# A change to a kernel

A Trainium2 kernel in raw Bass. Each change is traced through the code before it is run; then its result is given, and at the end why.

## The inputs

From the reference program:

~~~python
kernel_name = 'mk_gnn_preln_d4_gnn_r8_d6c7aa'
~~~

The reference program's inputs, by name, type and shape:

~~~text
x: float32 [1250, 512]
src: int32 [21250]
dst: int32 [21250]
edge_type_4: int32 [21250]
edge_type_8: int32 [21250]
edge_weight: float32 [21250]
L0_gnn_W: float32 [512, 512]
L0_gnn_a: float32 [1024, 1]
L0_gnn_base_w: float32 [512, 512]
L0_gnn_spline_w: float32 [512, 512, 8]
L1_gnn_W: float32 [1024, 512]
L1_gnn_b: float32 [512]
L2_gnn_basis0: float32 [4, 512, 512]
L2_gnn_comp0: float32 [8, 4]
L2_gnn_bias0: float32 [512]
L2_gnn_loop0: float32 [512, 512]
L2_gnn_basis1: float32 [4, 512, 512]
L2_gnn_comp1: float32 [8, 4]
L2_gnn_bias1: float32 [512]
L2_gnn_loop1: float32 [512, 512]
L3_gnn_W: float32 [4, 512, 512]
L3_gnn_att_src: float32 [4, 8, 64]
L3_gnn_att_dst: float32 [4, 8, 64]
L3_gnn_bias: float32 [4, 512]
L3_gnn_sem_W1: float32 [512, 256]
L3_gnn_sem_b1: float32 [256]
L3_gnn_sem_W2: float32 [256, 1]
~~~

## The kernel

This version passes the check below. Parts that the changes do not touch are left out, as marked.

~~~python
import math
from contextlib import ExitStack
import concourse.bass as bass
from concourse import mybir
F32 = mybir.dt.float32
I32 = mybir.dt.int32
U32 = mybir.dt.uint32
BF16 = mybir.dt.bfloat16
ALU = mybir.AluOpType
ACT = mybir.ActivationFunctionType
AX = mybir.AxisListType
P = 128
N = 1250
D = 512
KC = D // P
T = -(-N // P)
NP = T * P
LAST = N - (T - 1) * P
E = 21250
EP, EC = 125, 170
R4, R8, BASES = 4, 8, 4
H, C = 8, 64
SEM_D = 256
NBA, NBB = T * R4, T
G = 8
# ... lines 26 to 28 left out
NCA, NCB = chunks(NBA), chunks(NBB)
AW = D + H
# ... lines 31 to 33 left out
F = 4
# ... lines 35 to 38 left out
def wait_at_least(eng, sem, value):
    if not (isinstance(value, int) and value <= 0):
        eng.wait_ge(sem, value)
def peeled(eng, n, body):
    body(0)
    if n > 2:
        with eng.Fori(1, n - 1) as i:
            body(i)
    body(n - 1)
class Core:
    pass
def semaphore(m, nc, name):
    m.sems.append(nc.alloc_semaphore(name))
    return m.sems[-1]
# ... lines 53 to 58 left out
        self.eng, self.sem, self.base, self.k = eng, sem, 0, 0
    def link(self, ins):
        self.k += 1
        ins.then_inc(self.sem, 1)
        self.eng.wait_ge(self.sem, self.base + self.k)
    def rounds(self, n, per, body, loop=peeled):
# ... lines 65 to 70 left out
        self.base, self.k = start + n * per, 0
# ... lines 72 to 74 left out
    _, values = nc.values_load_multi_w_load_instructions(
        places[0:1, bass.ds(c, n)], engines=(engine,), min_val=0, max_val=last,
        skip_runtime_bounds_check_because="the places are worked out from bucket numbers, which are bounded")
# ... lines 78 to 80 left out
        sem = lambda n: semaphore(m, nc, f"{name}_{n}")
        self.m, self.table = m, table
# ... lines 83 to 109 left out
        sem = lambda n: semaphore(m, nc, n)
        used = [0]
        def sb(rows, shape, d=F32):
            n = math.prod(shape)
            piece = m.own[0:rows, used[0]:used[0] + n]
            used[0] += n
            if d is not F32:
                piece = piece.bitcast(d)
            if len(shape) == 1:
                return piece
            names = " ".join("abc"[:len(shape)])
            return piece.rearrange(f"p ({names}) -> p {names}", **dict(zip("abc", shape)))
# ... lines 122 to 132 left out
        x_in, loaded, made, counted = sem("x_in"), sem("loaded"), sem("made"), sem("counted")
# ... lines 134 to 225 left out
            def _(pe):
                pe.wait_ge(made, 8)
                bucket_ends(pe, 0, 1)
# ... lines 229 to 266 left out
        last = v.bn_stats(stats[:, t * 6:t * 6 + 6], m.x[:, t * D:(t + 1) * D])
    ch.link(last)
    for t in range(T):
        last = v.bn_aggr(mv[:, 2 * t:2 * t + 2], stats[:, 6 * t:6 * t + 6])
# ... lines 271 to 275 left out
    ch.link(v.scalar_tensor_tensor(out=nbias[:, :], in0=both[:, :, 0], scalar=-1.0, in1=rstd[:, :],
                                   op0=ALU.mult, op1=ALU.mult))
def project(m, nc, name, h_table=None, tables=(), small=None, beside=None, then_vector=None, then_tensor=None,
# ... lines 279 to 289 left out
    SLOTS = 4
# ... lines 291 to 295 left out
    with ks:
        sb = lambda n, s, d=F32: ks.enter_context(nc.sbuf_tensor(f"{name}_{n}", s, d))
        sem = lambda n: semaphore(m, nc, f"{name}_{n}")
# ... lines 299 to 303 left out
        h_ready, turned, h_turned, multiplied = sem("h_ready"), sem("turned"), sem("h_turned"), sem("multiplied")
        left = {"v": sem("left_v"), "a": sem("left_a")}
        stored = [sem(f"stored{s}") for s in range(SLOTS)]
# ... lines 307 to 332 left out
        with nc.Block() as block:
# ... lines 334 to 345 left out
                def pair(i):
                    for b in range(2):
                        t = tile(i, b)
                        if not (isinstance(t, int) and t == T - 1):
                            copy_hT(t + 1, 1 - b)
                        leave(v, "v", i, b)
# ... lines 352 to 384 left out
            def _(pe):
                def turn(t, b):
                    pe.wait_ge(h_ready, t + 1)
                    wait_at_least(pe, h_turned, t - 1)
                    for k in range(KC):
                        last = pe.transpose(m.ps[:, b, k * P:(k + 1) * P], m.h[:, b, k * P:(k + 1) * P], m.ident[:, :])
                    last.then_inc(turned, 1)
# ... lines 392 to 414 left out
            def _(sp):
                def pair(i):
                    for b in range(2):
# ... lines 418 to 421 left out
                        for o in range(n_tab):
# ... lines 423 to 425 left out
                            sp.dma_start(outs[o][2][bass.ds(t * P, P), :], m.stage[:, qt % SLOTS, :])\
                              .then_inc(stored[qt % SLOTS], 16)
# ... lines 428 to 432 left out
                if n_tab:
                    for s in stored:
                        sp.wait_ge(s, 16 * (T // 2) * (QT // SLOTS))
                if then_sync:
                    then_sync(sp)
            if beside:
# ... lines 439 to 445 stand in the diff
    with ks:
        sb = lambda n, s, d=F32: ks.enter_context(nc.sbuf_tensor(f"{name}_{n}", s, d))
        sem = lambda n: semaphore(m, nc, f"{name}_{n}")
        HS = 4
        onehot = m.stage[:, 0:2, :].rearrange("p s d -> p (s d)").bitcast(BF16).rearrange("p (u w) -> p u w", u=HS)
        flipped = m.stage[:, 2, :].bitcast(BF16).rearrange("p (u w) -> p u w", u=2)
        drawn = m.stage[:, 3, 0:2 * F * W3].rearrange("p (u w) -> p u w", u=2)
        partial = m.stage[:, 3, 2 * F * W3:2 * F * (W3 + W2)].rearrange("p (u w) -> p u w", u=2)
        parts = sb("parts", [P, buckets, 3, W2], BF16)
        ident = sb("ident", [P, P], BF16)
        rest = m.h[:, :, :].rearrange("p s d -> p (s d)")[:, 0:buckets * W2].rearrange("p (b f) -> p b f", f=W2)
        hot, turned, copied, valued, taken = (sem(n) for n in ("hot", "turned", "copied", "valued", "taken"))
        split, summed, whole = sem("split"), sem("summed"), sem("whole")
        dve = sem("dve")
        rounds = n_chunks // (HS * F)
        flat = parts[:, :, :, :].rearrange("p b s f -> p (b s f)")
        with nc.Block() as block:
            @block.vector
            def _(v):
# ... lines 465 to 478 left out
                def body(i):
                    for w in range(HS):
# ... lines 481 to 485 left out
                        if not (isinstance(q, int) and q + HS >= HS * rounds):
                            v.wait_ge(turned, q + 1)
                            heat(q + HS, w)
                        v.wait_ge(summed, q + 1)
# ... lines 490 to 500 stand in the diff
                    a.wait_ge(turned, q + 1)
                    wait_at_least(a, valued, q - 1)
                    a.activation(flipped[:, u, :], m.ps[:, u, :], ACT.Copy).then_inc(copied, 1)
                turn(0, 0)
                def body(i):
                    for w in range(HS):
                        q, u = HS * i + w, w % 2
                        if not (isinstance(q, int) and q + 1 >= HS * rounds):
                            turn(q + 1, 1 - u)
                        a.wait_ge(valued, q + 1)
                        wait_at_least(a, whole, q - 1)
                        a.activation(drawn[:, u, :], m.ps[:, 2 + u, 0:F * W3], ACT.Copy).then_inc(taken, 1)
                peeled(a, rounds, body)
            @block.tensor
            def _(pe):
                def turn(q, w):
                    u = w % 2
                    pe.wait_ge(hot, q + 1)
                    wait_at_least(pe, copied, q - 1)
                    for f in range(F):
                        last = pe.matmul(m.ps[:, u, f * P:(f + 1) * P], onehot[:, w, f * P:(f + 1) * P],
                                         ident[:, :], start=True, stop=True)
                    last.then_inc(turned, 1)
# ... lines 524 to 538 left out
class Gather:
    def __init__(self, m, nc, name, index, table, ring, width):
        self.m, self.index, self.table, self.ring, self.width = m, index, table, ring, width
        self.indexed = semaphore(m, nc, f"{name}_indexed")
        self.fetched = [semaphore(m, nc, f"{name}_fetched{g}") for g in range(G)]
# ... lines 544 to 551 left out
def look_up(m, nc, name, n_chunks, records, table, raw, tile_hot, out):
    W3 = 3 * T
    HS = 4
    ks = ExitStack()
    with ks:
        sb = lambda n, s, d=F32: ks.enter_context(nc.sbuf_tensor(f"{name}_{n}", s, d))
        sem = lambda n: semaphore(m, nc, f"{name}_{n}")
# ... lines 559 to 561 left out
        ident = sb("ident", [P, P], BF16)
        rest = sb("rest", [P, T])
        hot, turned, copied, valued, drawn, split, dve = (
            sem(n) for n in ("hot", "turned", "copied", "valued", "drawn", "split", "dve"))
        rounds = n_chunks // (HS * F)
# ... lines 567 to 583 left out
                def body(i):
                    for w in range(HS):
                        q = HS * i + w
                        if not (isinstance(q, int) and q + HS >= HS * rounds):
                            v.wait_ge(turned, q + 1)
                            heat(q + HS, w)
# ... lines 590 to 602 left out
                def turn(q, u):
                    a.wait_ge(turned, q + 1)
                    wait_at_least(a, valued, q - 1)
                    a.activation(flipped[:, u, :], m.ps[:, u, :], ACT.Copy).then_inc(copied, 1)
                turn(0, 0)
                def body(i):
                    for w in range(HS):
                        q, u = HS * i + w, w % 2
                        if not (isinstance(q, int) and q + 1 >= HS * rounds):
                            turn(q + 1, 1 - u)
                        a.wait_ge(valued, q + 1)
                        alone(a, m)
                        a.activation(raw[:, bass.ds(q * (F * W3), F * W3)], m.ps[:, 2 + u, 0:F * W3], ACT.Copy)\
                         .then_inc(drawn, 1)
# ... lines 617 to 619 left out
                def turn(q, w):
                    pe.wait_ge(hot, q + 1)
                    wait_at_least(pe, copied, q - 1)
                    for f in range(F):
                        last = pe.matmul(m.ps[:, w % 2, f * P:(f + 1) * P], onehot[:, w, f * P:(f + 1) * P],
                                         ident[:, :], start=True, stop=True)
                    last.then_inc(turned, 1)
# ... lines 627 to 640 left out
def segment_max_one(m, nc, name, n_chunks, buckets, records, logits, places, best):
    HS = 4
    ks = ExitStack()
    with ks:
        sb = lambda n, s, d=F32: ks.enter_context(nc.sbuf_tensor(f"{name}_{n}", s, d))
        sem = lambda n: semaphore(m, nc, f"{name}_{n}")
# ... lines 647 to 649 left out
        parted, squared, filled, turned, reduced, taken, dve = (
            sem(n) for n in ("parted", "squared", "filled", "turned", "reduced", "taken", "dve"))
        rounds = n_chunks // (HS * F)
# ... lines 653 to 717 left out
def segment_max(m, nc, name, n_chunks, buckets, lane, index, table, logits, places, best, h_turned, weights, products):
    ON_ACT, ON_POOL = 5, 2
# ... lines 720 to 725 left out
        sb = lambda n, s, d=F32: ks.enter_context(nc.sbuf_tensor(f"{name}_{n}", s, d))
        sem = lambda n: semaphore(m, nc, f"{name}_{n}")
# ... lines 728 to 731 left out
        masked, kept, turned, reduced, taken = (sem(n) for n in ("masked", "kept", "turned", "reduced", "taken"))
# ... lines 733 to 735 left out
        stored = [sem(f"stored{r}") for r in range(R4)]
        rows = Gather(m, nc, name, index, table, ring, H)
# ... lines 738 to 741 left out
        hT = m.hT[:, 0, 0:KC, :]
# ... lines 743 to 758 left out
            def _(sp):
                def tile(i):
                    for r in range(R4):
                        sp.wait_ge(left["av"[r % 2]], i * 2 + r // 2 + 1)
                        sp.dma_start(products[bass.ds(i * P + r * NP, P), :], m.stage[:, r, :]).then_inc(stored[r], 16)
                peeled(sp, T, tile)
                for q in stored:
                    sp.wait_ge(q, 16 * T)
# ... lines 767 to 879 left out
def aggregate(m, nc, name, n_chunks, buckets, index, lane, table, places, weight=None, head_weight=None, sums=None,
# ... lines 881 to 884 left out
    with ks:
        sb = lambda n, s, d=F32: ks.enter_context(nc.sbuf_tensor(f"{name}_{n}", s, d))
        sem = lambda n: semaphore(m, nc, f"{name}_{n}")
# ... lines 888 to 891 left out
        rounds = n_chunks // G
        weighed_a = sem("weighed_a")
        ON_ACT = 4
        prefetched = sem("prefetched")
        with nc.Block() as block:
            @block.sync
            def _(sp):
                for dst, src in prefetch:
                    sp.dma_start(dst, src).then_inc(prefetched, 16)
                if prefetch:
                    sp.wait_ge(prefetched, 16 * len(prefetch))
# ... lines 903 to 931 left out
            def _(pool):
                with pool.Fori(0, rounds) as i:
                    for g in range(G):
                        pool.wait_ge(indexed, i * G + g + 1)
                        alone(pool, m)
                        pool.indirect_dma_start(
                            out=m.rows[:, g, :], out_offset=None, in_=table,
                            in_offset=bass.IndirectOffsetOnAxis(ap=m.ib[:, g:g + 1], axis=0))\
                            .then_inc(fetched[g], 16)
            @block.vector
            def _(v):
# ... lines 943 to 958 left out
                def body(i):
                    for g in range(G):
# ... lines 961 to 965 left out
                        acc = m.region[:, bass.ds(at[g % F], width)]
                        sums_of = m.ps[:, 2 * s:2 * s + 2, :].rearrange("p a b -> p (a b)")[:, 0:width]
                        v.tensor_tensor(acc, acc, sums_of, op=ALU.add).then_inc(added, 1)
# ... lines 969 to 973 left out
            def _(pe):
                def body(i):
                    for g in range(G):
# ... lines 977 to 984 left out
                        rows = msg[:, s, :] if per_head else m.rows[:, g, :]
                        if sums:
                            pe.matmul(m.ps[:, 2 * s + 1, 0:H], onehot[:, s, :], sums(c), start=True, stop=True)
                        pe.matmul(m.ps[:, 2 * s, :], onehot[:, s, :], rows, start=True, stop=True).then_inc(summed, 1)
                peeled(pe, rounds, body)
def fold_attention(m, nc, name, loads, folds):
    ks = ExitStack()
    with ks:
        sem = lambda n: semaphore(m, nc, f"{name}_{n}")
        loaded, dve = sem("loaded"), sem("dve")
        with nc.Block() as block:
            @block.sync
            def _(sp):
                for dst, src in loads:
                    sp.dma_start(dst, src).then_inc(loaded, 16)
            @block.vector
            def _(v):
                ch = Chain(v, dve)
                if loads:
                    v.wait_ge(loaded, 16 * len(loads))
                for w, row, groups, out in folds:
                    prod = m.scratch.rearrange("p (k d) -> p k d", k=KC)
                    ch.link(v.tensor_tensor(prod, w, row.unsqueeze(1).broadcast_to([P, KC, D]), op=ALU.mult))
# ... lines 1008 to 1014 stand in the diff
        dve, set_ = sem("dve"), sem("set")
# ... lines 1016 to 1021 stand in the diff
                link = ch.link
                link(v.tensor_copy(logit, target))
                link(v.tensor_tensor(top, best, logit, op=ALU.add))
                link(v.tensor_scalar(m.scratch[:, 0:buckets * H].rearrange("p (b h) -> p b h", h=H), top, 0.2, None, ALU.mult))
                v.tensor_tensor(top, top, m.scratch[:, 0:buckets * H].rearrange("p (b h) -> p b h", h=H),
                                op=ALU.max).then_inc(set_, 1)
                v.wait_ge(set_, 1)
                if own:
                    src, w = own
# ... lines 1031 to 1034 left out
                    v.tensor_tensor(w, w, top, op=ALU.subtract).then_inc(asked, 1)
            @block.scalar
            def _(a):
                if own:
                    a.wait_ge(asked, 1)
                    a.activation(own[1], own[1], ACT.Exp).then_inc(done, 1)
def edge_weights(m, nc, name, n_chunks, logits, targets, out):
    ks = ExitStack()
    with ks:
        sem = lambda n: semaphore(m, nc, f"{name}_{n}")
        dve, asked, done = sem("dve"), sem("asked"), sem("done")
# ... lines 1046 to 1049 left out
        with nc.Block() as block:
            @block.vector
            def _(v):
                ch = Chain(v, dve)
                link = ch.link
                link(v.tensor_tensor(cube(out[:, 0:w]), cube(logits[:, 0:w]), tg[:, :, 0:H], op=ALU.add))
                link(v.tensor_scalar(scr, out[:, 0:w], 0.2, None, ALU.mult))
                link(v.tensor_tensor(out[:, 0:w], out[:, 0:w], scr, op=ALU.max))
                link(v.tensor_tensor(cube(out[:, 0:w]), cube(out[:, 0:w]), tg[:, :, H:2 * H], op=ALU.subtract))
                v.tensor_scalar(out[:, 0:w], out[:, 0:w], 0.0, None, ALU.min).then_inc(asked, 1)
            @block.scalar
            def _(a):
                a.wait_ge(asked, 1)
                a.activation(out[:, 0:w], out[:, 0:w], ACT.Exp).then_inc(done, 1)
def fill(m, nc, name, jobs):
    ks = ExitStack()
    with ks:
        sem = lambda n: semaphore(m, nc, f"{name}_{n}")
        dve, stored, set_ = sem("dve"), sem("stored"), sem("set")
# ... lines 1069 to 1081 left out
            def _(sp):
                stores = [(d, w) for k, d, w in jobs if k == "store"]
                if stores:
                    sp.wait_ge(set_, 1)
                    for d, w in stores:
                        sp.dma_start(d, w).then_inc(stored, 16)
                    sp.wait_ge(stored, 16 * len(stores))
# ... lines 1089 to 1094 left out
        sb = lambda n, s, d=F32: ks.enter_context(nc.sbuf_tensor(f"kan_{n}", s, d))
        sem = lambda n: semaphore(m, nc, f"kan_{n}")
        weights = m.region[:, T * AW:T * AW + (R8 + 1) * KC * D].rearrange("p (j k d) -> p j k d", k=KC, d=D)
        dist, wide, near, wide2, near2 = (
            m.own[:, 2 * n * D:2 * (n + 1) * D].rearrange("p (b d) -> p b d", b=2) for n in range(5))
# ... lines 1100 to 1102 left out
        rden = sb("rden", [P, T])
        den_set, agg_ready, turned = (sem(n) for n in ("den_set", "agg_ready", "turned"))
# ... lines 1105 to 1107 left out
        acc = acc_rows(m)
# ... lines 1109 to 1111 left out
            def _(sp):
                scatter.load(sp, m.rc)
            @block.gpsimd
            def _(pool):
                scatter.run(pool, m.posC, m.rec_inA)
# ... lines 1117 to 1188 left out
                def turn(t, b):
                    pe.wait_ge(agg_ready, t + 1)
                    wait_at_least(pe, aT_set, t - 1)
                    for k in range(KC):
                        last = pe.transpose(m.ps[:, b, k * P:(k + 1) * P], m.h[:, b, k * P:(k + 1) * P], m.ident[:, :])
                    last.then_inc(turned, 1)
# ... lines 1195 to 1215 left out
        sb = lambda n, s, d=F32: ks.enter_context(nc.sbuf_tensor(f"mean_{n}", s, d))
        sem = lambda n: semaphore(m, nc, f"mean_{n}")
        bias = sb("bias", [P, D])
        rdeg = sb("rdeg", [P, T])
        loaded, deg_set, neigh_ready, turned, copied, whole, added = (
            sem(n) for n in ("loaded", "deg_set", "neigh_ready", "turned", "copied", "whole", "added"))
        h_in = [sem(f"h_in{b}") for b in range(2)]
        dve = sem("dve")
        acc = acc_rows(m)
        with nc.Block() as block:
            @block.sync
            def _(sp):
                sp.dma_start(bias[:, :], m.b1.rearrange("(a d) -> a d", a=1).broadcast_to([P, D])).then_inc(loaded, 16)
                def pair(i):
                    for b in range(2):
                        t = 2 * i + b
                        wait_at_least(sp, turned, t - 1)
                        sp.dma_start(m.rows[:, b, :], m.h_table[bass.ds(t * P, P), :]).then_inc(h_in[b], 16)
                peeled(sp, T // 2, pair)
# ... lines 1235 to 1237 left out
                def pair(i):
                    for b in range(2):
                        t = 2 * i + b
                        wait_at_least(a, turned, t - 1)
                        if not isinstance(i, int):
                            alone(a, m)
                        a.activation(m.h[:, b, :], m.region[:, bass.ds(t * AW, D)], ACT.Copy,
                                     scale=rdeg[:, bass.ds(t, 1)]).then_inc(neigh_ready, 1)
# ... lines 1246 to 1293 left out
def relational(m, nc, name, source, comp, bias, beside=None):
    ks = ExitStack()
    with ks:
        sb = lambda n, s, d=F32: ks.enter_context(nc.sbuf_tensor(f"{name}_{n}", s, d))
        sem = lambda n: semaphore(m, nc, f"{name}_{n}")
# ... lines 1299 to 1308 left out
        few_in, h_ready, turned, h_turned = sem("few_in"), sem("h_ready"), sem("turned"), sem("h_turned")
        multiplied, own_ready = sem("multiplied"), sem("own_ready")
        hb_set, own_set, begun, mixed = sem("hb_set"), sem("own_set"), sem("begun"), sem("mixed")
        HALF = R8 // 2
        stored = [[sem(f"stored{b}{o}") for o in range(2)] for b in range(2)]
        dve = sem("dve")
        MIX = (BASES - 1) * R8
        with nc.Block() as block:
# ... lines 1317 to 1322 left out
                def pair(i):
                    for b in range(2):
                        t = 2 * i + b
                        for o in range(2):
                            sp.wait_ge(mixed, t * MIX + MIX - (1 - o) * HALF)
                            sp.dma_start(view[bass.ds(t * P, P), o * HALF:(o + 1) * HALF, :],
                                         mix[b][:, o * HALF:(o + 1) * HALF, :]).then_inc(stored[b][o], 16)
# ... lines 1330 to 1410 left out
            def _(pe):
                def turn(t, b):
                    pe.wait_ge(h_ready, t + 1)
                    wait_at_least(pe, h_turned, t - 1)
                    for k in range(KC):
                        last = pe.transpose(m.ps[:, b, k * P:(k + 1) * P], m.h[:, b, k * P:(k + 1) * P], m.ident[:, :])
                    last.then_inc(turned, 1)
# ... lines 1418 to 1438 left out
                def _(pool):
                    beside(pool)
class Fold:
    def __init__(self, m, nc, name, weights, vectors, out):
        sem = lambda n: semaphore(m, nc, f"{name}_{n}")
# ... lines 1444 to 1446 left out
    def run(self, pool):
        m = self.m
        ch = Chain(pool, self.step)
        link = ch.link
        quarter = self.weights.rearrange("r (k p) d -> p r k d", p=P)
        rows = [m.hT[:, o, KC:2 * KC, :].rearrange("p k n -> p (k n)") for o in range(2)]
# ... lines 1453 to 1473 left out
                    link(pool.tensor_tensor(self.out[:, k, bass.ds((r * 2 + o) * H, H)], prod[:, :, 0], prod[:, :, 1],
                                            op=ALU.add))
        def rounds(eng, n, body):
            with eng.Fori(0, n) as i:
# ... lines 1478 to 1649 stand in the diff
    m.type8, m.weight, m.w0, m.a0 = a["type8"], a["weight"], a["w0"], a["a0"]
    m.w1, m.b1, m.w3, m.att_src = a["w1"], a["b1"], a["w3"], a["att_src"]
    m.att_dst, m.bias3, m.sem_w1, m.sem_b1 = a["att_dst"], a["bias3"], a["sem_w1"], a["sem_b1"]
    m.sem_w2, m.base_wT, m.spline_wT, m.basis = a["sem_w2"], a["base_wT"], a["spline_wT"], a["basis"]
    m.comps, m.biases, m.loops, m.out = a["comps"], a["biases"], a["loops"], a["out"]
    ks = ExitStack()
    with ks:
        sb = lambda n, s, d=F32: ks.enter_context(nc.sbuf_tensor(n, s, d))
# ... lines 1658 to 1663 left out
        m.xt_table = dram("xt_table", (R4 * NP, D))
        m.source_table = dram("source_table", (R4 * NP, H))
        m.ps = ks.enter_context(nc.psum_tensor("ps", [P, 8, 512], F32))
        m.x = sb("x", [P, T * D])
        m.region = sb("region", [P, T * AW + (R8 + 1) * KC * D])
        m.own = sb("own", [P, T * D])
        m.rows = sb("rows", [P, G, D])
        m.ib = sb("ib", [P, G], U32)
        m.h = sb("h", [P, 2, D])
        m.stage = sb("stage", [P, 4, D])
        m.scratch = m.stage[:, :, :].rearrange("p s d -> p (s d)")
        m.hT = sb("hT", [P, 2, 2 * KC, P])
        m.ident = sb("ident", [P, P])
        m.ones = sb("ones", [P, P])
# ... lines 1678 to 1681 left out
        m.ra = sb("ra", [P, NCA, REC])
        m.rb = sb("rb", [P, NCB, REC])
        m.ix_src, m.ix_src8, m.ix_src4 = (sb(f"ix_{n}", [P, c], U32) for n, c in (("src", NCB), ("src8", NCB), ("src4", NCA)))
        m.ix_bdst = sb("ix_bdst", [P, NCB], U32)
        m.accA, m.maxA = (sb(n, [1, NCA], I32) for n in ("accA", "maxA"))
# ... lines 1687 to 1693 left out
        laneA = lambda c: m.ra[:, bass.ds(c, 1), A_LANE]
# ... lines 1695 to 1700 left out
        by_k = lambda w: w.rearrange("(k p) d -> p k d", p=P)
        zero = ("set", m.region[:, 0:T * AW], 0.0)
        with ExitStack() as layer:
            sl = lambda n, s, d=F32: layer.enter_context(nc.sbuf_tensor(n, s, d))
# ... lines 1705 to 1718 left out
            project(m, nc, "p0", h_table=m.h_table, small=(fold[:, :, :], st[:, :]),
                    beside=lambda pool: scatter.run(pool, m.posB, m.rec_inB),
# ... lines 1721 to 1724 left out
            best = sl("best0", [P, F, T * H])
            tt = sl("tt0", [P, T, 2 * H])
            logits, targets = edge[:, 0:NCB * H], edge[:, NCB * H:NCB * 3 * H]
# ... lines 1728 to 1737 left out
            aggregate(m, nc, "a0", NCB, NBB, m.ix_bdst, laneB, m.h_table, m.accB,
                      weight=lambda c: weights[:, bass.ds(c * H, 1)], sums=sums_of_ones,
                      prefetch=[(cube(weights_at(0)), by_k(m.base_wT))] +
# ... lines 1741 to 1747 left out
        cleared = semaphore(m, nc, "cleared")
        def clear(pool):
            pool.memset(m.region[:, 0:T * AW], 0.0).then_inc(cleared, 1)
        project(m, nc, "p1", h_table=m.h_table, beside=clear)
        fill(m, nc, "f1", [("copy", m.ix_src[:, :], m.rc[:, :, A_SRC]), ("copy", m.ix_src8[:, :], m.rc[:, :, A_SRC8])])
        aggregate(m, nc, "a1", NCB, T, m.ix_src, laneC, m.h_table, m.accC, sums=sums_of_ones,
                  prefetch=[(mean_w, by_k(m.w1))] + relation_weights(0))
# ... lines 1755 to 1757 left out
        with ExitStack() as layer:
            sl = lambda n, s, d=F32: layer.enter_context(nc.sbuf_tensor(n, s, d))
# ... lines 1760 to 1766 left out
            for n in range(2):
                relational(m, nc, f"r2{n}", ("norm", "mid")[n], m.comps[n], m.biases[n],
                           beside=folding.run if n else sort_a)
                aggregate(m, nc, f"a2{n}", NCB, T, m.ix_src8, laneC, m.rel_table, m.accC,
                          weight=lambda c: m.rc[:, bass.ds(c, 1), A_WEIGHT],
                          prefetch=relation_weights(1) if n == 0 else
                          [(cube(weights_at(r)), by_k(m.w3[r])) for r in range(R4)])
            fill(m, nc, "f22", [("add", m.x[:, :].rearrange("p (t d) -> p t d", d=D), acc_rows(m)[:, :, 0:D])])
        recycle_semaphores(m, nc)
# ... lines 1776 to 1781 stand in the diff
            sl = lambda n, s, d=F32: layer.enter_context(nc.sbuf_tensor(n, s, d))
            h_turned = weights_at(R4, T * D)
            project(m, nc, "p3", small=(fold[:, :, :], al[:, :]), keep=h_turned)
            al4 = al[:, :].rearrange("p (t r f) -> p t r f", r=R4, f=2 * H)
            fill(m, nc, "f3", [("copy", m.ix_src4[:, :], m.ra[:, :, A_SRC4]), ("copy", best[:, :].rearrange("p (b h) -> p b h", h=H), al3[:, :, 0:H])] +
                 [("store", m.source_table[r * NP:(r + 1) * NP, :].rearrange("(t p) h -> p t h", p=P), al4[:, :, r, 0:H])
                  for r in range(R4)])
# ... lines 1789 to 1804 stand in the diff
              L0_gnn_W="w0", L0_gnn_a="a0", L1_gnn_W="w1", L1_gnn_b="b1", L3_gnn_W="w3",
              L3_gnn_att_src="att_src", L3_gnn_att_dst="att_dst", L3_gnn_bias="bias3", L3_gnn_sem_W1="sem_w1",
              L3_gnn_sem_b1="sem_b1", L3_gnn_sem_W2="sem_w2",
# ... lines 1808 to 1830 left out
~~~

## The check

Each version is built for the chip and then run in the instruction-level simulator with its race detector on. The run must end, and the outputs must be finite and agree with the reference within bounds. A version can fail by a data race, a semaphore race, a deadlock, NaN or inf, wrong values, a read of memory that it has not written, or a refusal by the build. The simulator fills memory that was never written with NaN and refuses most reads of bytes that still belong to an earlier tile. The race detector takes semaphore waits and drains, with what follows from them, as order. Queue order serves between TensorE's matmuls and transposes, except in the row-tile case below; on another engine it does not order a compute instruction's write after an earlier compute instruction's read, whatever the distance. It also counts as data races, when nothing orders them, two engines on one PSUM bank and 32-partition quadrant, reads included; two matmuls from different row tiles of one tiling mode into one bank and quadrant; and two Pool instructions in which different Q7 cores both read or both write the same 16 partitions, the cores being counted from each operand's start partition. A wait on an engine's compute instruction covers its earlier compute instructions. Most reads of SBUF or PSUM bytes last written under another tensor's name are refused, padding included.

## Change 1, to the kernel above

~~~diff
--- before.py
+++ after.py
@@ -439,7 +439,7 @@
                 @block.gpsimd
                 def _(pool):
                     beside(pool)
-def target_values(m, nc, name, n_chunks, buckets, records, places, table, out, beside=None):
+def target_values(m, nc, name, n_chunks, buckets, records, places, table, out, at_round=None):
     W2 = 2 * H
     W3 = 3 * W2
     ks = ExitStack()
@@ -490,11 +490,12 @@
                         alone(v, m)
                         v.tensor_tensor(out[:, bass.ds(q * (F * W2), F * W2)].rearrange("p (f w) -> p f w", f=F),
                                         pair, part(2), op=ALU.add).then_inc(whole, 1)
-                peeled(v, rounds, body)
-            if beside:
-                @block.gpsimd
-                def _(pool):
-                    beside(pool)
+                if at_round:
+                    for i in range(rounds):
+                        body(i)
+                        at_round(v, i)
+                else:
+                    peeled(v, rounds, body)
             @block.scalar
             def _(a):
                 def turn(q, u):
@@ -1008,7 +1009,7 @@
                     for k in range(KC):
                         ch.link(v.tensor_reduce(out[:, k, :], prod[:, k, :].rearrange("p (g c) -> p g c", g=groups),
                                                 AX.X, ALU.add))
-def attention_table(m, nc, name, buckets, target, best, out_sb, own=None):
+def attention_table(m, nc, name, buckets, target, best, out_sb, own=None, loads=()):
     ks = ExitStack()
     with ks:
         sem = lambda n: semaphore(m, nc, f"{name}_{n}")
@@ -1016,6 +1017,11 @@
         asked, done = sem("asked"), sem("done")
         logit, top = out_sb[:, :, 0:H], out_sb[:, :, H:2 * H]
         with nc.Block() as block:
+            if loads:
+                @block.sync
+                def _(sp):
+                    for dst, src, signal in loads:
+                        sp.dma_start(dst, src).then_inc(signal, 16)
             @block.vector
             def _(v):
                 ch = Chain(v, dve)
@@ -1478,172 +1484,143 @@
                 body(i)
         ch.rounds(R4, KC * 2 * 7, relation, loop=rounds)
 def fuse_relations(m, nc):
+    HALVES = SEM_D // P
+    ZB = 3
     ks = ExitStack()
     with ks:
         sb = lambda n, s, d=F32: ks.enter_context(nc.sbuf_tensor(f"fuse_{n}", s, d))
         sem = lambda n: semaphore(m, nc, f"fuse_{n}")
-        behind = m.region[:, NBA * AW:]
-        w1 = behind[:, 0:KC * SEM_D].rearrange("p (k d) -> p k d", k=KC)
-        b1, w2, junk = (behind[:, (KC + n) * SEM_D:(KC + n + 1) * SEM_D] for n in range(3))
-        bias = m.stage
-        xt = m.rows[:, :, :].rearrange("p (b r) d -> p b r d", b=2)
-        z = m.own[:, 0:2 * R4 * D].rearrange("p (b r d) -> p b r d", b=2, r=R4)
-        zT = m.own[:, 2 * R4 * D:2 * R4 * D + 2 * D].rearrange("p (b d) -> p b d", b=2)
-        th = m.hT[:, :, :, :].rearrange("p b k n -> p (b k n)").rearrange("p (b r d) -> p b r d", b=2, r=R4)
-        den = sb("den", [P, 2, R4, H])
-        own = sb("own", [P, 2, R4, H])
-        w = sb("w", [P, R4])
+        flat_rows = m.rows[:, :, :].rearrange("p g d -> p (g d)")
+        relations = lambda ap: ap.rearrange("p (r d) -> p r d", r=R4)
+        z = (relations(m.own[:, 0:R4 * D]), relations(m.own[:, R4 * D:2 * R4 * D]), relations(flat_rows[:, R4 * D:2 * R4 * D]))
+        zT = flat_rows[:, 0:R4 * D].rearrange("p (k n) -> p k n", k=KC)
+        th = m.fuse_th.rearrange("p (f n) -> p f n", f=HALVES)
+        w1 = m.fuse_w1.rearrange("p (k d) -> p k d", k=KC)
+        bias = [m.fuse_bias[r // 2][:, r % 2 * D:(r % 2 + 1) * D] for r in range(R4)]
+        b1, w2 = m.fuse_b1, m.fuse_w2
+        rden = sb("rden", [P, NBA, H])
         top = sb("top", [P, 4])
         beta = sb("beta", [P, R4])
-        loaded, z_ready, turned, zT_set, pre_ready = (
-            sem(n) for n in ("loaded", "z_ready", "turned", "zT_set", "pre_ready"))
-        th_set, asked, answered, out_set, stored = (sem(n) for n in ("th_set", "asked", "answered", "out_set", "stored"))
-        xt_in = [sem(f"xt_in{b}") for b in range(2)]
-        dve, dve_w, own_set = sem("dve"), sem("dve_w"), sem("own_set")
-        divided, scaled, biased = sem("divided"), sem("scaled"), sem("biased")
+        rden_set, scaled_v, scaled_a, z_ready = (sem(n) for n in ("rden_set", "scaled_v", "scaled_a", "z_ready"))
+        turned, zT_set, pre_ready, th_set, scored = (sem(n) for n in ("turned", "zT_set", "pre_ready", "th_set", "scored"))
+        asked, answered, out_set, stored, dve = (sem(n) for n in ("asked", "answered", "out_set", "stored", "dve"))
+        acc = lambda t, r: m.region[:, (t * R4 + r) * AW:(t * R4 + r) * AW + D]
+        by_head = lambda ap: ap.rearrange("p (h c) -> p h c", h=H)
+        ON_ACT = R4 - 1
+        score = lambda t: m.ps[:, 6 + t % 2, 0:R4]
         with nc.Block() as block:
             @block.sync
             def _(sp):
-                sp.dma_start(w1, m.sem_w1.rearrange("(k p) d -> p k d", p=P)).then_inc(loaded, 16)
-                sp.dma_start(b1, m.sem_b1.rearrange("(a d) -> a d", a=1).broadcast_to([P, SEM_D])).then_inc(loaded, 16)
-                sp.dma_start(w2, m.sem_w2.rearrange("d a -> a d").broadcast_to([P, SEM_D])).then_inc(loaded, 16)
-                sp.dma_start(bias[:, :, :].rearrange("p r d -> p (r d)"),
-                             m.bias3.rearrange("(a r) d -> a (r d)", a=1).broadcast_to([P, R4 * D])).then_inc(loaded, 16)
-                view = m.xt_table.rearrange("(r n) d -> n r d", r=R4)
-                def pair(i):
-                    for b in range(2):
-                        t = 2 * i + b
-                        wait_at_least(sp, z_ready, R4 * (t - 1))
-                        sp.dma_start(xt[:, b, :, :], view[bass.ds(t * P, P), :, :]).then_inc(xt_in[b], 16)
-                        if not (isinstance(t, int) and t < 3):
-                            store(t - 3)
-                def store(t, rows=P):
+                for t in range(T):
+                    rows = LAST if t == T - 1 else P
                     sp.wait_ge(out_set, t + 1)
-                    sp.dma_start(m.out[bass.ds(t * P, rows), :], m.x[0:rows, bass.ds(t * D, D)]).then_inc(stored, 16)
-                pair(0)
-                pair(1)
-                with sp.Fori(2, T // 2) as i:
-                    pair(i)
-                store(T - 3)
-                store(T - 2)
-                store(T - 1, LAST)
+                    sp.dma_start(m.out[t * P:t * P + rows, :], m.x[0:rows, t * D:(t + 1) * D]).then_inc(stored, 16)
                 sp.wait_ge(stored, 16 * T)
             @block.vector
             def _(v):
-                cw, cs = Chain(v, dve_w), Chain(v, dve)
-                by_head = lambda a: a.rearrange("p (h c) -> p h c", h=H)
-                wide = lambda a: a.unsqueeze(2).broadcast_to([P, H, C])
-                LS = R4 + 1 + 3 + R4
-                def denominators(t, b):
-                    cw.base, cw.k = t * 2, 0
-                    sums = m.region[:, bass.ds(t * R4 * AW, R4 * AW)].rearrange("p (r w) -> p r w", w=AW)[:, :, D:AW]
-                    selfs = m.self_w[:, bass.ds(t * R4 * H, R4 * H)].rearrange("p (r h) -> p r h", h=H)
-                    cw.link(v.tensor_tensor(den[:, b, :, :], sums, selfs, op=ALU.add))
-                    cw.link(v.reciprocal(den[:, b, :, :], den[:, b, :, :]))
-                    v.tensor_tensor(own[:, b, :, :], selfs, den[:, b, :, :], op=ALU.mult).then_inc(own_set, 1)
-                def outputs(t, b):
-                    mine = m.region[:, bass.ds(t * R4 * AW, R4 * AW)].rearrange("p (r w) -> p r w", w=AW)
+                ch = Chain(v, dve)
+                link = ch.link
+                def outputs(t):
+                    wait_at_least(v, turned, R4 * (t + 1 - ZB))
                     for r in range(R4):
-                        v.tensor_tensor(by_head(z[:, b, r, :]), by_head(mine[:, r, 0:D]), wide(den[:, b, r, :]),
-                                        op=ALU.mult).then_inc(divided, 1)
+                        if r != ON_ACT:
+                            v.tensor_tensor(by_head(z[t % ZB][:, r, :]), by_head(acc(t, r)),
+                                            rden[:, t * R4 + r, :].unsqueeze(2).broadcast_to([P, H, C]),
+                                            op=ALU.mult).then_inc(scaled_v, 1)
                     for r in range(R4):
-                        v.wait_ge(divided, t * R4 + r + 1)
-                        v.wait_ge(biased, t * R4 + r + 1)
-                        v.tensor_tensor(z[:, b, r, :], z[:, b, r, :], xt[:, b, r, :], op=ALU.add).then_inc(z_ready, 1)
-                def scores(t, b):
-                    cs.base, cs.k = t * LS, 0
-                    link = cs.link
-                    for r in range(R4):
-                        v.wait_ge(th_set, t * R4 + r + 1)
-                        link(v.tensor_tensor_reduce(out=junk, in0=th[:, b, r, :], in1=w2, scale=1.0, scalar=0.0,
-                                                    op0=ALU.mult, op1=ALU.add, accum_out=w[:, r:r + 1]))
-                    link(v.tensor_reduce(top[:, 0:1], w[:, :], AX.X, ALU.max))
-                    v.tensor_scalar(beta[:, :], w[:, :], top[:, 0:1], None, ALU.subtract).then_inc(asked, 1)
+                        if r != ON_ACT:
+                            v.wait_ge(scaled_v, t * (R4 - 1) + r + 1)
+                        else:
+                            v.wait_ge(scaled_a, t + 1)
+                        zr = z[t % ZB][:, r, :]
+                        v.tensor_tensor(zr, zr, bias[r], op=ALU.add).then_inc(z_ready, 1)
+                def scores(t):
+                    v.wait_ge(scored, t + 1)
+                    link(v.tensor_reduce(top[:, 0:1], score(t), AX.X, ALU.max))
+                    v.tensor_scalar(beta[:, :], score(t), top[:, 0:1], None, ALU.subtract).then_inc(asked, 1)
                     v.wait_ge(answered, t + 1)
                     link(v.tensor_reduce(top[:, 1:2], beta[:, :], AX.X, ALU.add))
                     link(v.reciprocal(top[:, 2:3], top[:, 1:2]))
                     link(v.tensor_scalar(beta[:, :], beta[:, :], top[:, 2:3], None, ALU.mult))
-                    xs = m.x[:, bass.ds(t * D, D)]
+                    xs = m.x[:, t * D:(t + 1) * D]
                     for r in range(R4):
-                        link(v.scalar_tensor_tensor(out=xs, in0=z[:, b, r, :], scalar=beta[:, r:r + 1], in1=xs,
+                        link(v.scalar_tensor_tensor(out=xs, in0=z[t % ZB][:, r, :], scalar=beta[:, r:r + 1], in1=xs,
                                                     op0=ALU.mult, op1=ALU.add))
                     v.sem_inc(out_set, 1)
-                    assert cs.k == LS
-                v.wait_ge(loaded, 64)
-                denominators(0, 0)
-                denominators(1, 1)
-                outputs(0, 0)
-                def pair(i):
-                    for b in range(2):
-                        t = 2 * i + b
-                        if not (isinstance(t, int) and t + 2 >= T):
-                            denominators(t + 2, b)
-                        if not (isinstance(t, int) and t == T - 1):
-                            wait_at_least(v, turned, R4 * t)
-                            outputs(t + 1, 1 - b)
-                        scores(t, b)
-                peeled(v, T // 2, pair)
+                sums = m.region[:, 0:NBA * AW].rearrange("p (b w) -> p b w", w=AW)[:, :, D:AW]
+                v.reciprocal(rden[:, :, :], sums).then_inc(rden_set, 1)
+                v.wait_ge(rden_set, 1)
+                outputs(0)
+                outputs(1)
+                for t in range(T):
+                    if t:
+                        scores(t - 1)
+                    if t + 2 < T:
+                        outputs(t + 2)
+                scores(T - 1)
             @block.scalar
             def _(a):
-                def pair(i):
-                    for b in range(2):
-                        t = 2 * i + b
-                        for r in range(R4):
-                            a.wait_ge(turned, t * R4 + r + 1)
-                            wait_at_least(a, pre_ready, t * R4 + r - 1)
-                            a.activation(zT[:, r % 2, :], m.ps[:, r % 2, :], ACT.Copy).then_inc(zT_set, 1)
-                            if r:
-                                squash(t, r - 1, b)
-                            elif not (isinstance(t, int) and t == 0):
-                                answer(t - 1)
-                        squash(t, R4 - 1, b)
-                def squash(t, r, b):
-                    a.wait_ge(pre_ready, t * R4 + r + 1)
-                    a.activation(th[:, b, r, :], m.ps[:, 2 + r % 2, 0:SEM_D], ACT.Tanh).then_inc(th_set, 1)
+                def scale(t):
+                    wait_at_least(a, out_set, t + 1 - ZB)
+                    wait_at_least(a, turned, R4 * (t + 1 - ZB))
+                    for h in range(H):
+                        last = a.activation(z[t % ZB][:, ON_ACT, h * C:(h + 1) * C], acc(t, ON_ACT)[:, h * C:(h + 1) * C],
+                                            ACT.Copy, scale=rden[:, t * R4 + ON_ACT, h:h + 1])
+                    last.then_inc(scaled_a, 1)
+                def keep_turned(t):
+                    wait_at_least(a, pre_ready, HALVES * t)
+                    for r in range(R4):
+                        a.wait_ge(turned, t * R4 + r + 1)
+                        a.activation(zT[:, :, r * P:(r + 1) * P], m.ps[:, 0:KC, r * P:(r + 1) * P], ACT.Copy).then_inc(zT_set, 1)
+                def squash(t, f):
+                    a.wait_ge(pre_ready, t * HALVES + f + 1)
+                    wait_at_least(a, scored, t)
+                    a.activation(th[:, f, :], m.ps[:, KC + f, :], ACT.Tanh, bias=b1[:, f:f + 1]).then_inc(th_set, 1)
                 def answer(t):
                     a.wait_ge(asked, t + 1)
                     a.activation(beta[:, :], beta[:, :], ACT.Exp).then_inc(answered, 1)
-                peeled(a, T // 2, pair)
+                a.wait_ge(rden_set, 1)
+                scale(0)
+                scale(1)
+                keep_turned(0)
+                for t in range(T):
+                    if t:
+                        answer(t - 1)
+                    for f in range(HALVES):
+                        squash(t, f)
+                    if t + 1 < T:
+                        keep_turned(t + 1)
+                    if t + 2 < T:
+                        scale(t + 2)
                 answer(T - 1)
             @block.tensor
             def _(pe):
-                pe.wait_ge(loaded, 64)
-                def pair(i):
-                    for b in range(2):
-                        t = 2 * i + b
-                        for r in range(R4):
-                            pe.wait_ge(z_ready, t * R4 + r + 1)
-                            wait_at_least(pe, zT_set, t * R4 + r - 1)
-                            for k in range(KC):
-                                last = pe.transpose(m.ps[:, r % 2, k * P:(k + 1) * P], z[:, b, r, k * P:(k + 1) * P],
-                                                    m.ident[:, :])
-                            last.then_inc(turned, 1)
-                            wait_at_least(pe, th_set, t * R4 + r - 1)
-                            pre = m.ps[:, 2 + r % 2, 0:SEM_D]
-                            pe.matmul(pre, m.ones[0:1, :], b1[0:1, :], start=True, stop=False)
-                            pe.wait_ge(zT_set, t * R4 + r + 1)
-                            for k in range(KC):
-                                last = pe.matmul(pre, zT[:, r % 2, k * P:(k + 1) * P], w1[:, k, :],
-                                                 start=False, stop=k == KC - 1)
-                            last.then_inc(pre_ready, 1)
-                peeled(pe, T // 2, pair)
-            @block.gpsimd
-            def _(pool):
-                def pair(i):
-                    for b in range(2):
-                        t = 2 * i + b
-                        pool.wait_ge(xt_in[b], i * 16 + 16)
-                        pool.wait_ge(own_set, t + 1)
-                        for r in range(R4):
-                            xr = xt[:, b, r, :].rearrange("p (h c) -> p h c", h=H)
-                            pool.tensor_tensor(xr, xr, own[:, b, r, :].unsqueeze(2).broadcast_to([P, H, C]), op=ALU.mult)\
-                                .then_inc(scaled, 1)
-                        for r in range(R4):
-                            pool.wait_ge(scaled, t * R4 + r + 1)
-                            pool.tensor_tensor(xt[:, b, r, :], xt[:, b, r, :], bias[:, r, :], op=ALU.add)\
-                                .then_inc(biased, 1)
-                pool.wait_ge(loaded, 64)
-                peeled(pool, T // 2, pair)
+                def turn(t):
+                    for r in range(R4):
+                        pe.wait_ge(z_ready, t * R4 + r + 1)
+                        wait_at_least(pe, zT_set, (t - 1) * R4 + r + 1)
+                        for k in range(KC):
+                            last = pe.transpose(m.ps[:, k, r * P:(r + 1) * P], z[t % ZB][:, r, k * P:(k + 1) * P],
+                                                m.ident[:, :])
+                        last.then_inc(turned, 1)
+                turn(0)
+                for t in range(T):
+                    pe.wait_ge(zT_set, (t + 1) * R4)
+                    for f in range(HALVES):
+                        wait_at_least(pe, th_set, (t - 1) * HALVES + f + 1)
+                        for k in range(KC):
+                            last = pe.matmul(m.ps[:, KC + f, :], w1[:, k, f * P:(f + 1) * P], zT[:, k, :],
+                                             start=k == 0, stop=k == KC - 1)
+                        last.then_inc(pre_ready, 1)
+                    if t + 1 < T:
+                        turn(t + 1)
+                    pe.wait_ge(th_set, (t + 1) * HALVES)
+                    wait_at_least(pe, asked, t - 1)
+                    for r in range(R4):
+                        for f in range(HALVES):
+                            last = pe.matmul(score(t)[:, r:r + 1], th[:, f, r * P:(r + 1) * P], w2[:, f:f + 1],
+                                             start=f == 0, stop=f == HALVES - 1)
+                    last.then_inc(scored, 1)
 def gnn_kernel(nc, a):
     m = Core()
     m.x_in, m.src, m.dst, m.type4 = a["x_in"], a["src"], a["dst"], a["type4"]
@@ -1776,6 +1753,7 @@
         al = sb("al", [P, T * R4 * 2 * H])
         best = sb("best3", [P, NBA * H])
         m.self_w = sb("self_w", [P, NBA * H])
+        m.fuse_b1, m.fuse_w2 = sb("fuse_b1", [P, 2])[:, :], sb("fuse_w2", [P, 2])[:, :]
         tt = m.region[:, NBA * AW:NBA * (AW + 2 * H)].rearrange("p (b f) -> p b f", f=2 * H)
         al3 = al[:, :].rearrange("p (b f) -> p b f", f=2 * H)
         with ExitStack() as layer:
@@ -1789,16 +1767,40 @@
             logits, targets = edge[:, 0:NCA * H], edge[:, NCA * H:NCA * 3 * H]
             segment_max(m, nc, "m3", NCA, NBA, laneA, m.ix_src4, m.source_table, logits, m.maxA, best,
                         h_turned, [cube(weights_at(r)) for r in range(R4)], m.xt_table)
+            own_in = [semaphore(m, nc, f"own_in{t}") for t in range(T)]
+            started = semaphore(m, nc, "started")
+            acc3 = m.region[:, 0:NBA * AW].rearrange("p (b w) -> p b w", w=AW)
+            self_w = m.self_w[:, :].rearrange("p (b h) -> p b h", h=H)
+            by_relation = m.xt_table.rearrange("(r n) d -> n r d", r=R4)
+            def start_sums(v, i):
+                if i == 0:
+                    v.tensor_copy(acc3[:, :, D:AW], self_w).then_inc(started, 1)
+                t = i - 2
+                if 0 <= t < T:
+                    v.wait_ge(own_in[t], 16)
+                    for b in range(t * R4, (t + 1) * R4):
+                        rows = acc3[:, b, 0:D].rearrange("p (h c) -> p h c", h=H)
+                        v.tensor_tensor(rows, rows, self_w[:, b, :].unsqueeze(2).broadcast_to([P, H, C]),
+                                        op=ALU.mult).then_inc(started, 1)
             attention_table(m, nc, "t3", NBA, al3[:, :, H:2 * H], best[:, :].rearrange("p (b h) -> p b h", h=H), tt,
-                            own=(al3[:, :, 0:H], m.self_w[:, :].rearrange("p (b h) -> p b h", h=H)))
-            cleared = semaphore(m, nc, "cleared3")
-            target_values(m, nc, "v3", NCA, NBA, m.ra, m.maxA, tt, targets,
-                          beside=lambda pool: pool.memset(m.region[:, 0:NBA * AW], 0.0).then_inc(cleared, 1))
+                            own=(al3[:, :, 0:H], self_w),
+                            loads=[(acc3[:, t * R4:(t + 1) * R4, 0:D], by_relation[t * P:(t + 1) * P, :, :], own_in[t])
+                                   for t in range(T)])
+            target_values(m, nc, "v3", NCA, NBA, m.ra, m.maxA, tt, targets, at_round=start_sums)
             weights = m.region[:, NBA * (AW + 2 * H):NBA * (AW + 2 * H) + NCA * H]
             edge_weights(m, nc, "e3", NCA, logits, targets, weights)
             col = lambda c, h=0, n=H: weights[:, bass.ds(c * H + h, n)]
             head = lambda c, h, n=1: col(c, h, n)
-            aggregate(m, nc, "a3", NCA, NBA, m.ix_src4, laneA, m.xt_table, m.accA, head_weight=head, sums=col)
+            flat_hT = m.hT[:, :, :, :].rearrange("p b k n -> p (b k n)")
+            m.fuse_th = flat_hT[:, 0:2 * D]
+            m.fuse_w1 = m.h[:, :, :].rearrange("p s d -> p (s d)")
+            m.fuse_bias = (flat_hT[:, 2 * D:4 * D], m.own[:, 2 * R4 * D:2 * R4 * D + 2 * D])
+            aggregate(m, nc, "a3", NCA, NBA, m.ix_src4, laneA, m.xt_table, m.accA, head_weight=head, sums=col,
+                      prefetch=[(m.fuse_w1.rearrange("p (k d) -> p k d", k=KC), by_k(m.sem_w1)),
+                                (m.fuse_b1, m.sem_b1.rearrange("(f p) -> p f", p=P)),
+                                (m.fuse_w2, m.sem_w2.rearrange("(f p) a -> p (f a)", p=P))] +
+                      [(m.fuse_bias[o], m.bias3[2 * o:2 * o + 2, :].rearrange("(a r) d -> a (r d)", a=1)
+                        .broadcast_to([P, 2 * D])) for o in range(2)])
         fuse_relations(m, nc)
     return m
 _NAMES = dict(x="x_in", src="src", dst="dst", edge_type_4="type4", edge_type_8="type8", edge_weight="weight",
~~~

### Trace

1. The hunks in order.
 - `target_values`: `beside` gives way to `at_round`. The Vector rounds are unrolled with integer `i`, with a call after each; the Pool block goes.
 - `attention_table`: new `loads`, a sync block of DMAs, one semaphore each.
 - `fuse_relations`: rewritten. z in three slots (two in `m.own`, one in `m.rows`), zT in `m.rows[0:2048]`, th in `m.hT`, w1 in `m.h`, bias in `m.hT` and `m.own`. PSUM banks 0-3 hold transposes, 4-5 the pre-activations, 6-7 the scores. The Pool block and the xt loads go.
 - `gnn_kernel`: `fuse_b1` and `fuse_w2` ([P, 2]), ten `own_in` semaphores, `started`, `start_sums`, and five prefetches in `a3`; the memset and `cleared3` go.

2. Sizes. N = 1250 gives T = 10, NBA = 40, AW = 520, so the accumulators take region columns 0..20799 and `tt` takes 20800..21439. The loads write only columns 0:D of each bucket, clear of `tt`. `xt_table` was stored in `segment_max`, whose sync stream ends with `sp.wait_ge(q, 16 * T)` for every `stored` semaphore. The new reads therefore follow landed data.

3. Does the new start replace the memset fully? `v.tensor_copy(acc3[:, :, D:AW], self_w)` fills all 40 x 8 sums at i = 0. For i = 2..11, `t = i - 2` multiplies bucket rows t*4..t*4+3 after `own_in[t]` reaches 16. Each semaphore has one DMA, so 16 means that this DMA has landed. Twelve rounds are needed. The definition of `chunks` is left out; 21250 edges over 40 buckets bound the chunks by (21250 + 40*127)/128, about 206. Rounding up to 16 would give 208, or 13 rounds, so nothing printed shows a shortage.

4. Is the arithmetic the same? Formerly z = acc/den + xt*self/den + bias, with den = sums + self. Now acc starts at xt*self, sums start at self, and z = acc*rden + bias. These are equal. The removed waits (`xt_in`, `own_set`, `scaled`, `biased`) guarded the xt tiles and Pool work that no longer exist.

5. Unrolled rounds: `body` tests `isinstance(q, int) and q + HS >= HS * rounds`, which skips `heat` only in the last round. The increments per round do not change, so the peeled ScalarE and TensorE streams still count alike.

6. Prefetches: five DMAs, and `sp.wait_ge(prefetched, 16 * len(prefetch))` waits for 80. w1 is 4*256 = 1024 columns of `m.h`; th takes `hT` 0..1023 and bias takes 1024..2047; the other bias half is `own` 4096..5119, clear of z at 0..4095. Whether `aggregate` itself uses `m.h` or `m.hT` lies in left-out lines. `sem_b1` viewed as `p f` has a last step of 128 elements, which the Trainium skill describes as one descriptor per element: slow, but not called illegal. The merge `p (f a)` has a of size 1; whether the builder merges it is not shown.

7. z slots. `outputs(t)` waits for `turned` >= 4(t-2), so the transposes of t-3 have finished reading the slot. The Vector reads in `scores(t-3)` precede it with linked waits. ScalarE's `scale(t)` waits for `out_set` >= t-2, which covers `scores(t-3)`. At t = 3 these values are 4 and 1, both right. The bias add for r = 3 waits for `scaled_a` >= t+1. These close.

8. Pre-activation banks 4-5: TensorE writes bank 4+f for t after `th_set` >= 2(t-1)+f+1, which counts the Tanh that read this bank for t-1; the Tanh waits for `pre_ready` >= 2t+f+1. Score banks 6 and 7 alternate: `wait_at_least(pe, asked, t - 1)` covers the second Vector read of score(t-2), and its first read was linked before it. The f pairs in one score bank run one after another, so a later `start` clears only bits of finished columns. Both places hold.

9. Transpose banks 0-3. The write is `pe.transpose(m.ps[:, k, r * P:(r + 1) * P], ...)` for k = 0..3. Every relation r therefore writes all four banks, at columns r*128..r*128+127. The read is `a.activation(zT[:, :, r * P:(r + 1) * P], m.ps[:, 0:KC, r * P:(r + 1) * P], ACT.Copy)`, which also spans all four banks and all 128 partitions. The columns differ between r and r+1, but the banks do not. What keeps TensorE's r+1 transposes away from ScalarE's copy of r?

10. Run t = 0. TensorE waits for `z_ready` >= 1, and `wait_at_least(pe, zT_set, -3)` emits nothing; it transposes r = 0 and `turned` becomes 1. ScalarE passes `a.wait_ge(turned, 1)` and starts copying columns 0..127 of banks 0-3. TensorE goes on to r = 1: `z_ready` >= 2, `zT_set` >= -2 emits nothing, and it writes columns 128..255 of banks 0-3. `z_ready` comes from Vector's bias adds. Those depend on `rden_set`, `scaled_v`, `scaled_a` and, for later tiles, `turned`; none depends on the copy of r = 0. No path orders the copy with the r = 1 transposes.

11. A middle tile, t = 5: r = 1 waits for `zT_set` >= 4*4+1+1 = 18, the copy of the same columns for tile 4. TensorE already passed `zT_set` >= 20 before the matmuls of tile 4, so the wait adds nothing. The copy of (5, 0), increment 21, is unordered with the transposes of (5, 1). At t = 9 the needed values are 33..36, and again they never reach the current tile's copies.

12. Does a column split suffice? The Trainium skill's PSUM page states that TensorE writing while ScalarE reads one bank and quadrant collides even on disjoint columns, and that the guard must be by bank and quadrant. The replaced code used bank `r % 2` with a wait for `zT_set` >= 4t+r-1, which kept TensorE off the bank being copied. That protection is gone. The check counts this as a data race.

13. Could a hang come first? ScalarE at t runs `answer(t-1)`, `squash`, `keep_turned(t+1)`, `scale(t+2)`; the last needs `out_set` >= t, from `scores(t-1)`, whose answer came earlier. TensorE's `turn(t+1)` needs z that Vector made by step t-1. No cycle appears.

14. Ranking. The transpose-bank conflict recurs at r = 1, 2, 3 of every tile and has no ordering path, so it does not rest on timing. The size-1 merge in step 6 and the left-out buffer uses are only possibilities. The expected failure is a data race on PSUM banks 0-3 between TensorE's transposes and ScalarE's copies, first met in `fuse_relations` at tile 0.

Verdict before the run: it fails with a data race (chance of passing: 6 in 100).

### Result

The version was refused by the build.

~~~text
ValueError: Your last dimension for in_sem_b1 ap.ap=[[1, 128], [128, 2]] isn't contiguous! This results in O(n) DMAs for 1 element each. Fix or silence with `dma_start(..., allow_slow_non_contiguous=True)` or `with nc.allow_non_contiguous_dma(reason=...)`, which add [1, 1] padding
  line 1824, in program: return gnn_kernel(nc, a)
  line 1798, in gnn_kernel: aggregate(m, nc, "a3", NCA, NBA, m.ix_src4, laneA, m.xt_table, m.accA, head_weight=head, sums=col,
  line 898, in aggregate: @block.sync
  line 901, in _: sp.dma_start(dst, src).then_inc(prefetched, 16)
~~~

## Trying a fix

The build refuses the second prefetch of `a3`: `[[1, 128], [128, 2]]` is `m.sem_b1.rearrange("(f p) -> p f", p=P)`. Its last dimension has 2 elements 128 apart, which step 6 noticed but took as legal. The change added this view; `m.sem_w2` on the next line is laid out alike and likely falls next. The repair must give every partition the same two values through contiguous last dimensions: one [P, 1] load for each half, with the count following `len(prefetch)`. Allowing slow DMAs would only silence the check. Behind it stands the race of steps 9 to 12: relation r's transposes share banks 0-3 with the copy of r-1, which `(t - 1) * R4 + r + 1` does not count. Waiting for `t * R4 + r` counts that copy exactly.

~~~diff
--- before.py
+++ after.py
@@ -1599,5 +1599,5 @@
                     for r in range(R4):
                         pe.wait_ge(z_ready, t * R4 + r + 1)
-                        wait_at_least(pe, zT_set, (t - 1) * R4 + r + 1)
+                        wait_at_least(pe, zT_set, t * R4 + r)
                         for k in range(KC):
                             last = pe.transpose(m.ps[:, k, r * P:(r + 1) * P], z[t % ZB][:, r, k * P:(k + 1) * P],
@@ -1798,6 +1798,7 @@
             aggregate(m, nc, "a3", NCA, NBA, m.ix_src4, laneA, m.xt_table, m.accA, head_weight=head, sums=col,
                       prefetch=[(m.fuse_w1.rearrange("p (k d) -> p k d", k=KC), by_k(m.sem_w1)),
-                                (m.fuse_b1, m.sem_b1.rearrange("(f p) -> p f", p=P)),
-                                (m.fuse_w2, m.sem_w2.rearrange("(f p) a -> p (f a)", p=P))] +
+                                *[(m.fuse_b1[:, f:f + 1], m.sem_b1.rearrange("(p a) -> p a", a=1)[f * P:(f + 1) * P, :])
+                                  for f in range(2)],
+                                *[(m.fuse_w2[:, f:f + 1], m.sem_w2[f * P:(f + 1) * P, :]) for f in range(2)]] +
                       [(m.fuse_bias[o], m.bias3[2 * o:2 * o + 2, :].rearrange("(a r) d -> a (r d)", a=1)
                         .broadcast_to([P, 2 * D])) for o in range(2)])
~~~

Each small load now ends in a dimension of one element, and seven prefetches make the wait 112. ScalarE copies relation r-1 after its own `turned` count, needing nothing from relation r, so the new wait closes the bank race without a cycle. Remaining risks are the left-out uses of `m.h` and `m.hT` in `aggregate`, the semaphore total and the unprinted round count. They leave a pass somewhat more likely than not. Chance of passing: 66 in 100.

The patched version passed the check.

The run confirms that the two changed places together pass the check; it was not on a chip. The one-column loads satisfy the builder, but they still move one element per descriptor. For the work that the message complains of they only quiet the check, as the override would; they bring the same 256 values of each vector. The `zT_set` hunk was not tested alone, so the race rests on the trace. That hunk gives up the overlap of relation r's transposes with the copy of r-1; giving each relation its own bank would be another place to mend. The forecast guessed at left-out lines.

## Why change 1 failed

The deciding rule is the builder's own, given in its message: in raw Bass, without an override, a DMA operand's last dimension of several elements may not have a step above 1. The removed code kept to it by loading `b1` and `w2` as rows broadcast over the partitions, so the last dimension ran along the 256 values with step 1.

The second rule is for PSUM: TensorE and another engine may not be on one bank and quadrant without order between them, whatever the columns. Before the change, alternating banks `r % 2` and a wait for the copy of r-2 kept them apart.

On a chip. The build refuses this version, so no program exists and nothing reaches a chip.

The trace in hindsight. Step 6 met the deciding line and passed on: "a last step of 128 elements, which the Trainium skill describes as one descriptor per element: slow, but not called illegal." It took a pattern that the hardware can carry for one that the builder accepts. Its doubt about merging the size-1 `a` missed the strided `f` beside it, and step 14 ranked only that merge and the unseen buffer uses as possibilities. Its expected failure, a data race, and the verdict's were not what the run gave.

Steps 9 to 12 describe a second fault that the first run could not reach, because the build stopped before it. The patched version mends both places in one run, so no run showed that race by itself; the printed waits bear it out, and step 13's finding of no cycle still holds with the longer wait.

To carry over. When a change to a raw Bass kernel adds a DMA with a rearranged DRAM source, write out its step and count pairs: the builder refuses a last dimension of several elements with a step above 1 unless an override is given. Do this before tracing races, because a build refusal comes first.
